# A change to a kernel

A Trainium2 kernel in raw Bass. Each change is traced through the code before it is run; then its result is given, and at the end why.

## The inputs

From the reference program:

~~~python
kernel_name = 'mk_conv_preact_d4_conv_nhwc768_r4_c496a2'
~~~

The reference program's inputs, by name, type and shape:

~~~text
x: float32 [16, 14, 14, 192]
L0_conv_Wx: float32 [576, 192]
L0_conv_bx: float32 [576]
L0_conv_Wh: float32 [576, 192]
L0_conv_bh: float32 [576]
L0_conv_Wp: float32 [192, 192]
L1_conv_qkv_w: float32 [192, 576]
L1_conv_qkv_b: float32 [576]
L1_conv_proj_w: float32 [192, 192]
L1_conv_proj_b: float32 [192]
L1_conv_rel_pos_h: float32 [31, 16]
L1_conv_rel_pos_w: float32 [31, 16]
L2_conv_gate_w: float32 [8, 192]
L2_conv_fc1_w: float32 [8, 512, 192]
L2_conv_fc1_b: float32 [8, 512]
L2_conv_fc2_w: float32 [8, 192, 512]
L2_conv_fc2_b: float32 [8, 192]
L2_conv_w1_w: float32 [512, 192]
L2_conv_w1_b: float32 [512]
L2_conv_w3_w: float32 [512, 192]
L2_conv_w3_b: float32 [512]
L2_conv_w2_w: float32 [192, 512]
L2_conv_w2_b: float32 [192]
L3_conv_qkv_w: float32 [576, 192]
L3_conv_qkv_b: float32 [576]
L3_conv_proj_w: float32 [192, 192]
L3_conv_proj_b: float32 [192]
L3_conv_rel_pos_h: float32 [27, 16]
L3_conv_rel_pos_w: float32 [27, 16]
~~~

## The kernel

This version passes the check below. Parts that the changes do not touch are left out, as marked.

~~~python
import numpy as np
import concourse.bass as bass
from concourse import mybir
from contextlib import ExitStack
f32, f32r = mybir.dt.float32, mybir.dt.float32r
bf16, fp16 = mybir.dt.bfloat16, mybir.dt.float16
ALU = mybir.AluOpType
ACT = mybir.ActivationFunctionType
AXIS = mybir.AxisListType
B, H, W, C = 16, 14, 14, 192
T = H * W
N = B * T
CP, CB = 96, 2
HEADS, HD = 12, 16
PAIRS = HEADS // 2
G, GC = 32, C // 32
E, F = 8, 512
FB = F // 128
TB = 2 * T
NT = N // TB
TH = T // 2
# ... lines 22 to 24 left out
class Scope:
# ... lines 26 to 35 left out
    def sb(self, name, shape, dt=f32):
        return self.stack.enter_context(self.nc.sbuf_tensor(f"{self.tag}_{name}", shape, dt))
    def ps(self, name, banks=1):
        return self.stack.enter_context(self.nc.psum_tensor(f"{self.tag}_{name}", [128, banks, 512], f32))
    def sem(self, name):
        self.sems.append(self.nc.alloc_semaphore(f"{self.tag}_{name}"))
        return self.sems[-1]
class GroupNorm:
    CHUNK = 4
# ... lines 45 to 58 left out
        self.stats, self.mv, self.dev, self.spread, self.mean_g = (bufs[n] for n in ("stats", "mv", "dev", "spread", "mean_g"))
        self.std, self.rstd, self.shift, self.avg, self.eps, self.xn = (bufs[n] for n in ("std", "rstd", "shift", "avg", "eps", "xn"))
        self.x_in, self.avg_in, self.chan, self.chan2, self.mean_ready, self.var_ready = (
            s.sem(n) for n in ("x_in", "avg_in", "chan", "chan2", "mean_ready", "var_ready"))
        self.mean_copied, self.dev_ready, self.dev2, self.spread_ready, self.std_ready, self.rstd_ready = (
            s.sem(n) for n in ("mean_copied", "dev_ready", "dev2", "spread_ready", "std_ready", "rstd_ready"))
        self.shift_ready, self.xn_ready, self.xh_ready, self.eps_ready, self.row_ready = (
            s.sem(n) for n in ("shift_ready", "xn_ready", "xh_ready", "eps_ready", "row_ready"))
# ... lines 67 to 71 left out
    def load(self, sp, x_dram, group_avg):
        sp.dma_start(self.avg[:, :], group_avg).then_inc(self.avg_in, 16)
        for n, loaded in enumerate(self.x_chunk):
            cols = slice(n * self.CHUNK * T, (n + 1) * self.CHUNK * T)
            for k in range(CB):
                sp.dma_start(self.x(k, cols), x_dram[:, k, cols]).then_inc(loaded, 16)
# ... lines 78 to 96 left out
    def normalize(self, dve, between=None):
        dve.wait_ge(self.std_ready, 1)
        dve.reciprocal(self.rstd[:, :, :], self.std[:, :, :]).then_inc(self.rstd_ready, 1)
        dve.wait_ge(self.rstd_ready, 1)
        dve.scalar_tensor_tensor(self.shift[:, :, :].rearrange("p k b -> p (k b)"), self.mean_g[:, :, :].rearrange("p k b -> p (k b)"), -1.0,
                                 self.rstd[:, :, :].rearrange("p k b -> p (k b)"), ALU.mult, ALU.mult).then_inc(self.shift_ready, 1)
        dve.wait_ge(self.shift_ready, 1)
        for b in range(B + 1):
            if b < B:
# ... lines 106 to 113 stand in the diff
                between(b)
    def low(self, eng, b, k):
        cols = slice(b * T, (b + 1) * T)
        eng.wait_ge(self.xh_ready, CB * b + CB)
# ... lines 118 to 129 stand in the diff
        pe.wait_ge(self.avg_in, 16)
        pe.wait_ge(self.chan2, CB * B)
        pe.matmul(mean_sums, self.avg[:, :], self.mv[:, :, :, 0], start=True, stop=True).then_inc(self.mean_ready, 1)
        pe.wait_ge(self.spread_ready, 1)
        pe.matmul(var_sums, self.avg[:, :], self.spread[:, :, :], start=True, stop=True).then_inc(self.var_ready, 1)
    def scalar(self, act, var_sums, between=None):
# ... lines 136 to 139 left out
        for b in range(B):
            for k in range(CB):
                cols = slice(b * T, (b + 1) * T)
# ... lines 143 to 146 left out
def split(eng, whole, high, low, high_ready, low_ready, count):
    eng.tensor_copy(high, whole).then_inc(high_ready, 1)
    eng.wait_ge(high_ready, count + 1)
    eng.tensor_tensor(low, whole, high.bitcast(f32), ALU.subtract).then_inc(low_ready, 1)
def product3(pe, out, wh, wl, xh, xl, start=True, stop=True, blocks=CB):
    terms = [(w, x, k) for k in range(blocks) for w, x in ((wh, xh), (wl, xh), (wh, xl))]
    for n, (w, x, k) in enumerate(terms):
        last = pe.matmul(out, w(k), x(k), start=start and n == 0, stop=stop and n == len(terms) - 1)
    return last
def gru_inputs(nc, x_in, group_avg, x_sb, xh, xl, wx_dram, bx_dram, bh_dram, gates_in, cand_in, ahead):
    with Scope(nc, "gi") as s:
# ... lines 158 to 160 left out
        bx, bh, bias, bias_s = s.sb("bx", [128, 6]), s.sb("bh", [128, 6]), s.sb("bias", [128, 6]), s.sb("bias_s", [128, 6])
        whole = s.sb("whole", [128, 2, TB])
        rest = s.sb("rest", [128, 2, TB])
        ps = s.ps("ps", 4)
        mean_sums, var_sums = (s.ps(n)[:CP, 0, :CB * B] for n in ("mean_sums", "var_sums"))
        norm = GroupNorm(s, lambda k, cols: x_sb[:, k, cols], xh, xl)
# ... lines 167 to 173 left out
        with nc.Block() as block:
            @block.sync
            def _(sp):
# ... lines 177 to 180 left out
                for dst, src in ahead:
                    sp.dma_start(dst, src).then_inc(ahead_in, 16)
# ... lines 183 to 189 stand in the diff
                        dst = [gates_in[:, :, p, j, 2 * n:2 * n + 2] for p in range(3)]
                        pool.wait_ge(p1, g + 1)
                        pool.tensor_tensor(dst[2], view(rest[:, g % 2, :]), dst[1], ALU.subtract).then_inc(p2, 1)
# ... lines 193 to 253 left out
        ident, bhs = s.sb("ident", [128, 128], bf16), s.sb("bhs", [128, 2, B])
# ... lines 255 to 258 left out
        tr, tz, zc, rn, cand, tn, kept, new, half = (s.sb(n, [128, 2, 2 * B]) for n in names)
        ps_r, ps_n, ps_z = s.ps("ps_r", 2), s.ps("ps_n", 2), s.ps("ps_z", 2)
        prep, weights_ready = s.sem("prep"), s.sem("weights_ready")
        most_ready, most_turned, all_ready, spread, scale_ready = (
            s.sem(n) for n in ("most_ready", "most_turned", "all_ready", "spread", "scale_ready"))
# ... lines 264 to 398 left out
        ps = s.ps("ps", 4)
        loaded, summed, added, stored = s.sem("loaded"), s.sem("summed"), s.sem("added"), s.sem("stored")
# ... lines 401 to 445 left out
HALVES = 2 * B
LANES = 128
BLOCKS = (2 * N + E * (LANES - 1)) // LANES
# ... lines 449 to 457 left out
class Arena:
# ... lines 459 to 462 left out
    def place(self, at, *shape, dt=f32):
        self.count += 1
        return self.nc.alloc_sbuf_tensor_at(f"{self.name}_{self.count}", [128, *shape], dt, offset=self.base + 4 * at)
QUADS = HEADS // 4
ROWS = 106
AT_Q, AT_K, AT_V = 4 * N, 6 * N, 8 * N
AT_QKA = AT_V + 2 * B * C
# ... lines 470 to 482 stand in the diff
    LOADS = 12
    with Scope(nc, tag) as s:
# ... lines 485 to 514 stand in the diff
        mean_sums, var_sums = ps[:CP, 0, :CB * B], ps[:CP, 1, :CB * B]
        ident_ready = s.sem("ident_ready")
        sel_in, filled, weights_in, rel_in, const_in, x_in_again = s.sem("sel_in"), s.sem("filled"), s.sem("weights_in"), s.sem("rel_in"), s.sem("const_in"), s.sem("x_in_again")
        w_high, w_low, wv_high, wv_low, wo_high, wo_low, rh_ready, rl_ready = (
            s.sem(n) for n in "w_high w_low wv_high wv_low wo_high wo_low rh_ready rl_ready".split())
        item_summed, item_high, item_low = s.sem("item_summed"), s.sem("item_high"), s.sem("item_low")
        rel_summed, rel_high, rel_low = s.sem("rel_summed"), s.sem("rel_high"), s.sem("rel_low")
        v_summed, v_ready, ones_ready, vh_ready, vl_ready = (s.sem(n) for n in "v_summed v_ready ones_ready vh_ready vl_ready".split())
        qk_stored, rel_stored = [s.sem(f"qk{n}_stored") for n in range(QUADS)], s.sem("rel_stored")
# ... lines 524 to 536 stand in the diff
                return tile.rearrange("p (b h w) -> p h b w", b=B, h=H)[:, n:n + 2, :, :]
            return tile.rearrange("p (b h w) -> p w b h", b=B, h=H)[:, n:n + 2, :, :]
        def rel_bank(r):
            return REL0_BANK + r % 2 if r < REL else R_BANK
        def rel_sums(r):
            return ps[:56, rel_bank(r), :448].rearrange("p (u b w) -> p u b w", u=2, b=B)
        rel_of_step = {2 * B * quad + at: REL * (quad + 1) + j for quad in range(QUADS - 1) for j, at in enumerate(REL_STEPS)}
# ... lines 544 to 570 stand in the diff
                    for part in range(2):
                        sp.dma_start(qk_dram[quad, part, :, cols].bitcast(f32), qk_of(quad)[:, part, cols].bitcast(f32)).then_inc(qk_stored[quad], 16)
                def store_rel(quad, which):
                    sp.wait_ge(rel_low, REL * quad + 7 * which + 7)
                    for part in range(2):
                        sp.dma_start(rel_dram[quad, 2 * part + which, :, :].bitcast(f32),
                                     rel_tile(REL * quad + 7 * which)[64 * part:64 * part + 56, :].bitcast(f32)).then_inc(rel_stored, 16)
                def load(p, half):
                    quad, at = divmod(p, 2)
                    cols = slice(half * N // 2, (half + 1) * N // 2)
                    if p == 0:
                        sp.wait_ge(filled, 2)
                    else:
                        sp.wait_ge(t_summed, B * (p - 1) + B // 2 * (half + 1))
                    sp.wait_ge(qk_stored[quad], 64)
                    sp.wait_ge(rel_stored, 64 * (quad + 1))
                    def move(dst, row, src):
                        rows = src.shape[1]
                        sp.dma_start(dst[row:row + rows, :, cols].bitcast(f32), src[:, :, cols].rearrange("h r n -> r h n").bitcast(f32)).then_inc(half_in[half], 16)
                    qk = qk_dram[quad].rearrange("c (g h a r) n -> c g a h r n", g=2, h=2, a=2)[:, at]
                    rel = rel_dram[quad].rearrange("c (g h r) n -> c g h r n", g=2, h=2)[:, at]
                    for row, part in ((0, 0), (16, 1), (32, 0)):
                        move(q, row, qk[part, 0])
                    for row, part in ((0, 0), (16, 0), (32, 1)):
                        move(k, row, qk[part, 1])
                    for kind in range(3):
                        move(q, 48 + 14 * kind, rel[kind])
# ... lines 598 to 647 stand in the diff
                    quad, n = divmod(c, NT)
                    cols = slice(n * TB, (n + 1) * TB)
                    if quad == 0:
                        norm.await_images(pe, 2 * n + 2)
                    if c >= 4:
                        pe.wait_ge(item_low, c - 3)
                    product3(pe, ps[:, c % 4, :TB], lambda b: wh[:CP + 1, quad, b, :], lambda b: wl[:CP + 1, quad, b, :],
                             lambda b: xh[:, b, cols], lambda b: xl[:, b, cols]).then_inc(item_summed, 1)
# ... lines 656 to 698 left out
                def logits_by_key(g):
# ... lines 700 to 704 left out
                    for head in range(2):
                        for half in range(2):
                            keys = slice(b * T + half * TH, b * T + (half + 1) * TH)
                            last = pe.matmul(ps[:TH, T_BANK + 2 * (g % 2) + head, half * T:half * T + T], k[:ROWS, head, keys],
                                             q[:ROWS, head, queries], start=True, stop=True)
                    last.then_inc(t_summed, 1)
                def weigh_values(g):
                    p, b = divmod(g, B)
                    pe.wait_ge(pl_ready, g + 1)
# ... lines 714 to 729 stand in the diff
                pe.wait_ge(wv_low, 1)
                pe.wait_ge(norm.row_ready, 2)
# ... lines 732 to 746 left out
                for i in range(IMAGES + LAG):
# ... lines 748 to 751 left out
                    if i in rel_of_step:
                        rel(rel_of_step[i])
                    if i >= LAG:
                        weigh_values(i - LAG)
# ... lines 756 to 778 stand in the diff
                    quad, n = divmod(c, NT)
                    if c == NT:
                        norm.await_images(act, B)
# ... lines 782 to 787 stand in the diff
                    act.wait_ge(v_summed, i + 1)
                    act.activation(v[:TH, i, :], ps[:TH, V_BANK + i % 2, :C], ACT.Copy).then_inc(v_ready, 1)
# ... lines 790 to 797 stand in the diff
                    item(n)
# ... lines 799 to 805 stand in the diff
                last_order(item, value)
                for i in range(IMAGES + 2):
                    if 1 <= i <= IMAGES:
                        b = (i - 1) % B
                        act.wait_ge(x_ready, i)
                        act.activation(q[96:98, :, b * T:(b + 1) * T], ps[64:66, R_BANK, :TB].rearrange("p (h t) -> p h t", h=2), ACT.Copy).then_inc(x_copied, 1)
                    if i >= 2:
                        g = i - 2
                        act.wait_ge(t_summed, g + 1)
                        if g >= 4:
                            act.wait_ge(o_summed, g - 3)
                        banks = ps[:TH, T_BANK + 2 * (g % 2):T_BANK + 2 * (g % 2) + 2, :TB]
                        act.activation(ph[:TH, g % 4, :, :], banks, ACT.Exp).then_inc(p_high, 1)
                        if g >= 2:
                            act.wait_ge(pl_ready, g - 1)
# ... lines 821 to 832 stand in the diff
                    quad, n = divmod(c, NT)
                    dve.wait_ge(item_high, c + 1)
                    tile = qk_of(quad)
                    cols = slice(n * TB, (n + 1) * TB)
                    dve.scalar_tensor_tensor(tile[:, 1, cols], ps[:, c % 4, :TB], signs[:, 0:1], tile[:, 0, cols].bitcast(f32),
                                             ALU.mult, ALU.subtract).then_inc(item_low, 1)
                def rel(r):
                    dve.wait_ge(rel_high, r + 1)
                    dve.tensor_tensor(rel_out(r, 64), rel_sums(r), rel_out(r, 0).bitcast(f32), ALU.subtract).then_inc(rel_low, 1)
                def split_values(p, part):
# ... lines 843 to 869 stand in the diff
                norm.await_images(dve, B)
# ... lines 871 to 881 stand in the diff
                                          AXIS.X, ALU.max).then_inc(mx_ready, 1)
                        m = mx[:TH, i % 2, :]
# ... lines 884 to 907 stand in the diff
                            dve.wait_ge(x_in_again, 16)
                            dve.wait_ge(const_in, 32)
                        for m in range(CB):
                            x = xy[:CP, m, y * TB:(y + 1) * TB]
                            dve.wait_ge(y_summed, 2 * y + m + 1)
                            dve.scalar_tensor_tensor(x, ps[:CP, 4 + 2 * (y % 2) + m, :TB], bias[:, m:m + 1], x, ALU.add, ALU.add).then_inc(added, 1)
# ... lines 914 to 916 left out
def route(nc, ins, x_dram, arena, rows_dram, logits, ident, packed, w13, w2s, wh, wl, w2h, w2l):
    CHUNK, SLOTS = 4, 4
    XA, XB, LA, LB = range(4)
    x = arena.place(0, 2, N)
    xn = arena.place(2 * N, 2, 2, T)
    rows = arena.place(2 * N + 4 * T, SLOTS, 2, 128)
    with Scope(nc, "ro") as s:
        stats, mv = s.sb("stats", [128, 2, B, 6]), s.sb("mv", [128, 2, B, 2])
        mean, dev, spread, std, rstd, shift = (s.sb(n, [128, 2, B]) for n in "mean dev spread std rstd shift".split())
        avg, eps = s.sb("avg", [128, 2, 2, 128]), s.sb("eps", [128, 1])
        g = s.sb("g", [128, 2, E])
        ra, rb, rl = s.sb("ra", [128, 128 + 2 * E], f32r), s.sb("rb", [128, E + 128], f32r), s.sb("rl", [64, E + 128], f32r)
        ps = s.ps("ps", 4)
        mean_sums, var_sums = (s.ps(n)[:, 0, :2 * B] for n in ("mean_sums", "var_sums"))
        x_in, const_in = [s.sem(f"x_in{n}") for n in range(B // CHUNK)], s.sem("const_in")
        chan, chan2, eps_ready, mean_ready, mean_copied, dev_ready, dev2, spread_ready, var_ready = (
            s.sem(n) for n in "chan chan2 eps_ready mean_ready mean_copied dev_ready dev2 spread_ready var_ready".split())
        std_ready, rstd_ready, shift_ready, xn_ready, xh_ready = (
            s.sem(n) for n in "std_ready rstd_ready shift_ready xn_ready xh_ready".split())
        la_ready, lb_ready, gate_ready, const_ready = (s.sem(n) for n in "la_ready lb_ready gate_ready const_ready".split())
        turned, even_rows, odd_rows = (s.sem(n) for n in "turned even_rows odd_rows".split())
        ahead_in, high_ready, low_ready = s.sem("ahead_in"), s.sem("high_ready"), s.sem("low_ready")
        stored = [s.sem(f"stored{n}") for n in range(SLOTS)]
# ... lines 940 to 1097 left out
def mixture(nc, ins, x_dram, y_dram, arena, rows_dram, picked_dram, logits, ident, packed, wh, wl, w2h, w2l):
    GATHERS, OUTS, LAG = 6, 4, 5
# ... lines 1100 to 1107 left out
    at = AT_SHARED
# ... lines 1109 to 1117 left out
        const = s.sb("const", [128, 128 + 2 * BLOCKS + 64 + 25 + 64 + 1 + TH])
# ... lines 1119 to 1127 left out
        m1, m2, km, e2, den, w1, w2 = (s.sb(n, [128, HALVES]) for n in "m1 m2 km e2 den w1 w2".split())
        count, blocks_of, base, ends, base_slot = (s.sb(n, [128, E]) for n in "count blocks_of base ends base_slot".split())
        over_steps, before = s.sb("over_steps", [128, E, 25]), s.sb("before", [128, E, E])
        slot, block_no, lane = (s.sb(n, [128, 2, HALVES]) for n in "slot block_no lane".split())
# ... lines 1132 to 1134 left out
        at = 0
# ... lines 1136 to 1140 left out
        ps = s.ps("ps", 8)
# ... lines 1142 to 1145 left out
        const_in, small_in, raw_in = s.sem("const_in"), s.sem("small_in"), [s.sem(f"raw_in{e}") for e in range(E)]
# ... lines 1147 to 1153 left out
        xt_in, stored = [s.sem(f"xt_in{n}") for n in range(3)], [s.sem(f"stored{n}") for n in range(3)]
# ... lines 1155 to 1159 left out
        scaled, mixed, y_turned, added, done = (s.sem(n) for n in "scaled mixed y_turned added done".split())
# ... lines 1161 to 1587 left out
def experts_layer(nc, ins, x_in, y_out, scratch):
    with Scope(nc, "l2") as s:
        arena = Arena(nc, s, "l2_arena", ARENA)
        logits, ident = s.sb("logits", [128, HALVES, 3 * E]), s.sb("ident", [128, 128])
        w13, w2s = arena.place(AT_TILES + 4 * TB, 2, 2, F), arena.place(AT_TILES + 12 * TB, FB, C)
        packed = packed_tile(arena)
        wh, wl = arena.place(AT_SHARED, 2, 2, F, dt=f32r), arena.place(AT_SHARED + 4 * F, 2, F, dt=f32r)
        w2h, w2l = (arena.place(AT_SHARED + 6 * F + n * FB * C, FB, C, dt=f32r) for n in range(2))
        route(nc, ins, x_in, arena, scratch["rows"], logits, ident, packed, w13, w2s, wh, wl, w2h, w2l)
# ... lines 1597 to 1618 stand in the diff
    rows = wqkv[:, :2 * C].reshape(CB, CP, 2, QUADS, 4, HD)
    wqk[:CP] = rows.transpose(1, 3, 0, 4, 2, 5).reshape(CP, QUADS, CB, 128)
    wqk[CP, :, 0] = bqkv[:2 * C].reshape(2, QUADS, 4, HD).transpose(1, 2, 0, 3).reshape(QUADS, 128)
# ... lines 1622 to 1626 left out
    r = np.zeros((4, 2, HD, H + W, 4, H), np.float32)
    for n in range(H):
        for a, table in ((0, rel_h), (H, rel_w)):
# ... lines 1630 to 1637 stand in the diff
    return np.ascontiguousarray(np.moveaxis(a.reshape(*a.shape[:-1], CB, CP), (-1, -2), (0, 1)))
def twice(a):
    return np.stack([a[..., :128], np.concatenate([a[..., 128:], a[..., 128:]], -1)], -2)
def lay_out_experts(a):
# ... lines 1642 to 1649 left out
    tail = w1[:, :, 1].copy()
# ... lines 1651 to 1654 left out
    row = np.arange(128)[:, None]
# ... lines 1656 to 1666 left out
def lay_out(i):
# ... lines 1668 to 1673 left out
    o["bx"] = np.ascontiguousarray(twice(a["L0_conv_bx"].reshape(3, C)).reshape(6, 128).T)
    o["bh"] = np.ascontiguousarray(twice(a["L0_conv_bh"].reshape(3, C)).reshape(6, 128).T)
    o["bhn"] = np.ascontiguousarray(twice(a["L0_conv_bh"][2 * C:]).T)
# ... lines 1677 to 1684 stand in the diff
                               a["L3_conv_rel_pos_h"], a["L3_conv_rel_pos_w"]))
    o.update(lay_out_experts(a))
# ... lines 1687 to 1690 left out
def kernel(**inputs):
# ... lines 1692 to 1695 left out
    ins = {k[3:-5]: nc.dram_tensor(k, v.shape, mybir.dt.from_np(v.dtype), kind="ExternalInput").ap() for k, v in arrays.items()}
# ... lines 1697 to 1700 left out
~~~

## The check

Each version is built for the chip and then run in the instruction-level simulator with its race detector on. The run must end, and the outputs must be finite and agree with the reference within bounds. A version can fail by a data race, a semaphore race, a deadlock, NaN or inf, wrong values, a read of memory that it has not written, or a refusal by the build. The simulator fills memory that was never written with NaN and refuses most reads of bytes that still belong to an earlier tile.

## Change 1, to the kernel above

~~~diff
--- before.py
+++ after.py
@@ -106,8 +106,8 @@
                 if b >= 2:
                     self.await_images(dve, b - 1)
                 for k in (1, 0):
-                    dve.tensor_scalar(self.xn[:, k, b % 2, :], self.x(k, slice(b * T, (b + 1) * T)), self.rstd[:, k, b:b + 1],
-                                      self.shift[:, k, b:b + 1], ALU.mult, ALU.add).then_inc(self.xn_ready, 1)
+                    dve.scalar_tensor_tensor(self.xn[:, k, b % 2, :], self.x(k, slice(b * T, (b + 1) * T)), self.rstd[:, k, b:b + 1],
+                                             self.shift[:, k, b:b + 1].to_broadcast([CP, T]), ALU.mult, ALU.add).then_inc(self.xn_ready, 1)
             if b >= 1:
                 self.low(dve, b - 1, 0)
             if between:
@@ -118,12 +118,12 @@
         eng.wait_ge(self.xn_ready, CB * b + CB)
         eng.tensor_tensor(self.xl[:CP, k, cols], self.xn[:, k, b % 2, :], self.xh[:CP, k, cols].bitcast(f32),
                           ALU.subtract).then_inc(self.low_ready[k], 1)
-    def gpsimd(self, pool):
+    def rows(self, pool):
         if self.one_row:
             pool.memset(self.xh[CP:CP + 1, :, :].bitcast(f32), 1.0).then_inc(self.row_ready, 1)
             pool.wait_ge(self.row_ready, 1)
             pool.memset(self.xl[CP:CP + 1, :, :].bitcast(f32), 0.0).then_inc(self.row_ready, 1)
-            pool.wait_ge(self.row_ready, 2)
+    def lows(self, pool):
         for b in range(B):
             self.low(pool, b, 1)
     def tensor(self, pe, mean_sums, var_sums):
@@ -183,7 +183,7 @@
                 sp.wait_ge(ahead_in, 16 * len(ahead))
             @block.gpsimd
             def _(pool):
-                norm.gpsimd(pool)
+                norm.lows(pool)
                 for n in range(NT):
                     for j in range(4):
                         g = n * 4 + j
@@ -470,13 +470,13 @@
 AT_QKB = AT_QKA + 2 * N
 AT_REL = AT_QKB + 2 * N
 AT_W = AT_REL + 2 * 28 * 56
-AT_VS = AT_W + 2 * (QUADS * CB * 128 + CB * C + CB * C)
-ATTENTION = AT_VS + 2 * B * 2 * 34
-def attention_layer(nc, tag, ins, x_in, y_out, qk_dram, rel_dram):
+AT_VS = AT_W + 2 * (QUADS * CB * 128 + CB * C + QUADS * C)
+ATTENTION = AT_VS + 2 * B * 2 * 33
+def attention_layer(nc, tag, ins, x_in, y_out, qk_dram, rel_dram, sums_dram):
     IMAGES = PAIRS * B
     LAG = 4
     REL = 14
-    REL_STEPS = (1, 2, 4, 5, 7, 8, 10, 11, 13, 14, 16, 17, 19, 20)
+    REL_STEPS = (1, 2, 4, 5, 7, 8, 10, 13, 14, 16, 17, 19, 20, 22)
     S_BANK, R_BANK, T_BANK, O_BANK = 0, 2, 3, 7
     REL0_BANK, V_BANK = 4, 6
     EARLY_V = 16
@@ -485,30 +485,40 @@
         arena = Arena(nc, s, f"{tag}_arena", ATTENTION)
         xh, xl = arena.place(0, CB, N, dt=f32r)[:CP + 1], arena.place(2 * N, CB, N, dt=f32r)[:CP + 1]
         ph, p32, pl = arena.place(0, 4, 2, TB, dt=f32r), arena.place(N, 2, 2, TB), arena.place(N + 4 * TB, 2, 2, TB, dt=f32r)
-        rel_h, rel_w = arena.place(2 * N, N, dt=f32r), arena.place(3 * N, N, dt=f32r)
-        oh, ol = arena.place(2 * N, 2, CB, TB, dt=f32r), arena.place(2 * N + 4 * TB, 2, CB, TB, dt=f32r)
+        rel_tiles = arena.place(2 * N, N, dt=f32r)
+        o_quad = [arena.place(at, N) for at in (3 * N, AT_QKB, AT_QKB + N)]
         x_raw, q = arena.place(AT_Q, CB, N), arena.place(AT_Q, 2, N, dt=f32r)
         rel_h0, rel_w0 = arena.place(AT_Q, N, dt=f32r), arena.place(AT_Q + N, N, dt=f32r)
         k = arena.place(AT_K, 2, N, dt=f32r)
         v = arena.place(AT_V, 2 * B, C)
         qk_a, qk_b = arena.place(AT_QKA, 2, N, dt=f32r), arena.place(AT_QKB, 2, N, dt=f32r)
         w_raw, at = [], AT_QKB
-        for dims in ((QUADS, CB, 128), (CB, C), (28, 56), (CB, CB, CP)):
+        for dims in ((QUADS, CB, 128), (CB, C), (28, 56), (QUADS, CB, CP)):
             w_raw.append(arena.place(at, *dims))
             at += int(np.prod(dims))
-        xy = arena.place(AT_QKB, CB, N)
+        pick_raw = arena.place(at, QUADS, 128)[:64]
+        xy = arena.place(AT_QKA, CB, N)
+        o = arena.place(AT_W, 2, 2, TB)
+        at, tail = AT_Q, []
+        for part in range(3):
+            tail.append(arena.place(at, 2, QUADS, TB, dt=f32 if part == 0 else f32r))
+            at += 2 * QUADS * TB
+        hn, oh, ol = tail
+        den, rec, spread = arena.place(at, 2, TB), arena.place(at + 2 * TB, 2, TB), arena.place(at + 4 * TB, 2, TB, dt=f32r)
         rh, rl = arena.place(AT_REL, 28, 56, dt=f32r), arena.place(AT_REL + 28 * 56, 28, 56, dt=f32r)
         at = AT_W
         w_split = []
-        for dims in ((QUADS, CB, 128), (CB, C), (CB, CB, CP)):
+        for dims in ((QUADS, CB, 128), (CB, C), (QUADS, CB, CP)):
             for part in range(2):
                 w_split.append(arena.place(at, *dims, dt=f32r))
                 at += int(np.prod(dims))
         wh, wl, wvh, wvl, woh, wol = w_split
-        vs = arena.place(AT_VS, 2 * B, 2, 34, dt=f32r)
-        sel, signs, ident, bias = s.sb("sel", [128, T]), s.sb("signs", [128, 1]), s.sb("ident", [128, TH]), s.sb("bias", [CP, CB])
+        vs = arena.place(AT_VS, 2 * B, 2, 33, dt=f32r)
+        const, small = arena.place(AT_VS, T + TH), s.sb("small", [128, CB + 1])
+        sel, ident = const[:, :T], const[:, T:]
+        bias, signs = small[:CP, :CB], small[:, CB:]
+        pick = s.sb("pick", [64, QUADS, 128], f32r)
         mx, mt, ones_at = s.sb("mx", [128, 2, 4]), s.sb("mt", [128, 4, 2], bf16), s.sb("ones_at", [128, TH], bf16)
-        rec, total = s.sb("rec", [128, 4]), s.sb("total", [128, 4, HD])
         ps = s.ps("ps", 8)
         norm = GroupNorm(s, lambda block, cols: x_raw[:CP, block, cols], xh, xl, one_row=True,
                          place=v[:CP, EARLY_V:, :].rearrange("p i c -> p (i c)"))
@@ -524,13 +534,15 @@
         half_in = [s.sem("first_in"), s.sem("second_in")]
         s_summed, mx_ready, mh_ready, ml_ready = (s.sem(n) for n in "s_summed mx_ready mh_ready ml_ready".split())
         x_ready, x_copied, t_summed, p_high, p_ready, pl_ready = (s.sem(n) for n in "x_ready x_copied t_summed p_high p_ready pl_ready".split())
-        o_summed, o_read, o_ready = (s.sem(n) for n in "o_summed o_read o_ready".split())
-        turned, oh_ready, ol_ready, y_summed, added, stored = (s.sem(n) for n in "turned oh_ready ol_ready y_summed added stored".split())
+        o_summed, o_ready, o_free, sums_stored = s.sem("o_summed"), s.sem("o_ready"), [s.sem("even_free"), s.sem("odd_free")], s.sem("sums_stored")
+        den_in, rec_ready, spread_high, spread_low, spread_zero, pick_ready = (s.sem(n) for n in "den_in rec_ready spread_high spread_low spread_zero pick_ready".split())
+        spread_summed, hn_ready, oh_ready, ol_ready, y_summed, added, stored = (
+            s.sem(n) for n in "spread_summed hn_ready oh_ready ol_ready y_summed added stored".split())
         def qk_of(quad):
             return (qk_a, qk_b, qk_a)[quad]
         def rel_tile(r):
             quad, j = divmod(r, REL)
-            return ((rel_h0, rel_w0) if quad == 0 else (rel_h, rel_w))[j // 7]
+            return (rel_h0, rel_w0)[j // 7] if quad == 0 else rel_tiles
         def rel_out(r, low):
             tile, n = rel_tile(r)[low:low + 56, :], 2 * (r % 7)
             if r % REL < 7:
@@ -544,27 +556,25 @@
         def first_order(rel, item):
             for j in range(REL):
                 rel(j)
-                if j % 2 == 1:
-                    item(NT + j // 2)
-            item(2 * NT - 1)
+                if j % 4 == 3:
+                    item(NT + j // 4)
         def last_order(item, value):
-            for n in range(NT):
-                item(2 * NT + n)
-                if n < 4:
-                    for i in range(EARLY_V + 4 * n, EARLY_V + 4 * n + 4):
+            for n in range(2 * NT - 3):
+                item(NT + 3 + n)
+                if n < 8:
+                    for i in range(EARLY_V + 2 * n, EARLY_V + 2 * n + 2):
                         value(i)
         with nc.Block() as block:
             @block.sync
             def _(sp):
-                sp.dma_start(sel[:, :], ins["sel"]).then_inc(sel_in, 16)
                 norm.load(sp, x_in, ins["group_avg"])
                 sp.dma_start(w_raw[0][:CP + 1], ins[tag + "_wqk"]).then_inc(weights_in, 16)
                 sp.dma_start(w_raw[1][:CP + 1], ins[tag + "_wv"]).then_inc(weights_in, 16)
-                sp.dma_start(signs[:, :], ins["signs"]).then_inc(weights_in, 16)
+                sp.dma_start(small[:, :], ins[tag + "_small"]).then_inc(weights_in, 16)
+                sp.dma_start(const[:, :], ins["attention_const"]).then_inc(const_in, 16)
                 sp.dma_start(w_raw[2][:, :, :], ins[tag + "_rel"]).then_inc(rel_in, 16)
-                sp.dma_start(w_raw[3][:CP], ins[tag + "_wo"]).then_inc(rel_in, 16)
-                sp.dma_start(ident[:TH, :], ins["ident98"]).then_inc(const_in, 16)
-                sp.dma_start(bias[:, :], ins[tag + "_bo"]).then_inc(const_in, 16)
+                sp.dma_start(w_raw[3][:, :, :, :], ins[tag + "_wo"]).then_inc(rel_in, 16)
+                sp.dma_start(pick_raw[:, :, :], ins["pick"]).then_inc(const_in, 16)
                 def store_qk(quad, half):
                     sp.wait_ge(item_low, NT * quad + 4 * half + 4)
                     cols = slice(half * N // 2, (half + 1) * N // 2)
@@ -598,50 +608,82 @@
                     move(q, 90, rel[3][:, 0:6])
                     move(q, 98, rel[3][:, 6:14])
                     sp.dma_start(q[96:98, :, cols].bitcast(f32), k[ROWS:ROWS + 2, :, cols].bitcast(f32)).then_inc(half_in[half], 16)
+                def store_products(g):
+                    p, b = divmod(g, B)
+                    sp.wait_ge(o_ready, g + 1)
+                    slot, row = b // 2 % 2, 64 * (p % 2)
+                    cols = slice((b - 1) * T, (b + 1) * T)
+                    for head in range(2):
+                        sp.dma_start(o_quad[p // 2][row + 32 * head:row + 32 * head + 32, cols], o[0:32, slot, head, :]).then_inc(o_free[slot], 16)
+                    sp.dma_start(sums_dram[2 * p:2 * p + 2, cols].rearrange("(a h) n -> a h n", a=1), o[32:33, slot, :, :]).then_inc(sums_stored, 16)
+                def main_step(i):
+                    if i % B == B // 2 + 1 and i // B + 1 < PAIRS:
+                        load(i // B + 1, 0)
+                    if i % B == 1 and B < i < IMAGES:
+                        load(i // B, 1)
+                    if i >= 2 and (i - 1) in rel_of_step and rel_of_step[i - 1] % 7 == 6:
+                        quad, j = divmod(rel_of_step[i - 1], REL)
+                        store_rel(quad, j // 7)
+                    if i == 2 * B + REL_STEPS[-1] + 1:
+                        sp.wait_ge(rel_summed, QUADS * REL)
+                        sp.wait_ge(qk_stored[2], 64)
+                        sp.dma_start(xy[:CP, :, :], x_in).then_inc(x_in_again, 16)
+                    g = i - LAG
+                    if g >= 0 and g % 2 == 1:
+                        store_products(g)
                 store_qk(0, 0)
                 store_qk(0, 1)
                 store_rel(0, 0)
-                store_qk(1, 0)
                 store_rel(0, 1)
                 load(0, 0)
+                store_qk(1, 0)
                 store_qk(1, 1)
                 load(0, 1)
                 store_qk(2, 0)
                 store_qk(2, 1)
-                for quad in range(QUADS):
-                    load(2 * quad + 1, 0)
-                    if quad + 1 < QUADS:
-                        store_rel(quad + 1, 0)
-                    load(2 * quad + 1, 1)
-                    if quad + 1 < QUADS:
-                        store_rel(quad + 1, 1)
-                        if quad == 0:
-                            sp.wait_ge(qk_stored[1], 64)
-                            sp.dma_start(xy[:CP, :, :], x_in).then_inc(x_in_again, 16)
-                        load(2 * quad + 2, 0)
-                        load(2 * quad + 2, 1)
+                for i in range(IMAGES + LAG):
+                    main_step(i)
+                sp.wait_ge(sums_stored, 16 * IMAGES // 2)
                 for n in range(NT):
                     cols = slice(n * TB, (n + 1) * TB)
-                    sp.wait_ge(added, 2 * n + 2)
-                    sp.dma_start(y_out[:, :, cols], xy[:CP, :, cols]).then_inc(stored, 16)
+                    if n >= 2:
+                        sp.wait_ge(rec_ready, n - 1)
+                    sp.dma_start(den[:HEADS, n % 2, :], sums_dram[:, cols]).then_inc(den_in, 16)
+                    if n >= 3:
+                        m = n - 3
+                        sp.wait_ge(added, 2 * m + 2)
+                        sp.dma_start(y_out[:, :, m * TB:(m + 1) * TB], xy[:CP, :, m * TB:(m + 1) * TB]).then_inc(stored, 16)
+                for m in range(NT - 3, NT):
+                    sp.wait_ge(added, 2 * m + 2)
+                    sp.dma_start(y_out[:, :, m * TB:(m + 1) * TB], xy[:CP, :, m * TB:(m + 1) * TB]).then_inc(stored, 16)
                 sp.wait_ge(stored, 16 * NT)
             @block.gpsimd
             def _(pool):
-                pool.memset(vs[:, :, :, 32:34].bitcast(f32), 1.0).then_inc(ones_ready, 1)
-                pool.wait_ge(sel_in, 16)
+                norm.rows(pool)
+                pool.wait_ge(norm.row_ready, 2)
+                pool.wait_ge(rel_in, 32)
+                split(pool, w_raw[2][:, :, :], rh[:, :, :], rl[:, :, :], rh_ready, rl_ready, 0)
+                split(pool, w_raw[3][:, :, :, :], woh[:, :, :, :], wol[:, :, :, :], wo_high, wo_low, 0)
+                pool.wait_ge(wo_low, 1)
+                norm.lows(pool)
+                pool.wait_ge(const_in, 32)
                 for head in range(2):
                     pool.tensor_copy(k[:, head, :].rearrange("p (b t) -> p b t", b=B),
-                                     sel[:, :].rearrange("p (b t) -> p b t", b=1).to_broadcast([128, B, T])).then_inc(filled, 1)
-                pool.wait_ge(rel_in, 32)
-                split(pool, w_raw[2][:, :, :], rh[:, :, :], rl[:, :, :], rh_ready, rl_ready, 0)
-                split(pool, w_raw[3][:CP], woh[:CP], wol[:CP], wo_high, wo_low, 0)
-                norm.gpsimd(pool)
+                                     sel.rearrange("p (b t) -> p b t", b=1).to_broadcast([128, B, T])).then_inc(filled, 1)
+                pool.wait_ge(filled, 2)
+                pool.wait_ge(ident_ready, 1)
+                pool.memset(vs[:, :, :, 32:33].bitcast(f32), 1.0).then_inc(ones_ready, 1)
                 for g in range(IMAGES):
                     pool.wait_ge(p_ready, g + 1)
                     if g >= 2:
                         pool.wait_ge(o_summed, g - 1)
                     pool.tensor_tensor(pl[:TH, g % 2, :, :], p32[:TH, g % 2, :, :], ph[:TH, g % 4, :, :].bitcast(f32),
                                        ALU.subtract).then_inc(pl_ready, 1)
+                for n in range(NT):
+                    pool.wait_ge(oh_ready, n + 1)
+                    if n >= 2:
+                        pool.wait_ge(y_summed, 2 * n - 2)
+                    pool.tensor_tensor(ol[:, n % 2, :, :], hn[:, n % 2, :, :], oh[:, n % 2, :, :].bitcast(f32), ALU.subtract).then_inc(ol_ready, 1)
             @block.tensor
             def _(pe):
                 def item(c):
@@ -714,16 +756,13 @@
                     if b % 4 == 0:
                         pe.wait_ge(vl_ready, 4 * p + b // 4 + 1)
                     if g >= 1:
-                        pe.wait_ge(o_read, 2 * g)
-                    for half in range(2):
-                        for head in range(2):
-                            at = (2 * half + head) * 34
-                            for keys in range(2):
-                                cols = slice(keys * T + half * TH, keys * T + half * TH + TH)
-                                pe.matmul(ps[:TH, O_BANK, at:at + 34], ph[:TH, g % 4, head, cols], vs[:TH, 2 * b + keys, head, :],
-                                          start=keys == 0, stop=False)
-                                last = pe.matmul(ps[:TH, O_BANK, at:at + 34], pl[:TH, g % 2, head, cols], vs[:TH, 2 * b + keys, head, :],
-                                                 start=False, stop=keys == 1)
+                        pe.wait_ge(o_ready, g)
+                    for head in range(2):
+                        out = ps[:33, O_BANK, head * T:head * T + T]
+                        for keys in range(2):
+                            cols = slice(keys * T, keys * T + T)
+                            pe.matmul(out, vs[:TH, 2 * b + keys, head, :], ph[:TH, g % 4, head, cols], start=keys == 0, stop=False)
+                            last = pe.matmul(out, vs[:TH, 2 * b + keys, head, :], pl[:TH, g % 2, head, cols], start=False, stop=keys == 1)
                     last.then_inc(o_summed, 1)
                 norm.tensor(pe, mean_sums, var_sums)
                 pe.wait_ge(w_low, 1)
@@ -756,23 +795,24 @@
                     if 1 <= i <= IMAGES:
                         logits_by_key(i - 1)
                 pe.wait_ge(wo_low, 1)
+                pe.wait_ge(pick_ready, 1)
+                pe.wait_ge(spread_zero, 1)
                 for n in range(NT + 1):
                     if n < NT:
-                        pe.wait_ge(o_ready, min(IMAGES, IMAGES - B + 2 * n + 2))
-                        if n >= 2:
-                            pe.wait_ge(ol_ready, 2 * n - 2)
-                        for c in range(CB):
-                            for j in range(4):
-                                last = pe.transpose(ps[:CP, 2 * (n % 2) + c, j * TH:j * TH + TH], v[:TH, 4 * n + j, c * CP:c * CP + CP], ident[:TH, :])
-                            last.then_inc(turned, 1)
+                        pe.wait_ge(spread_low, n + 1)
+                        if n >= 1:
+                            pe.wait_ge(hn_ready, QUADS * n)
+                        for c in range(QUADS):
+                            last = pe.matmul(ps[:, c, :TB], pick[:, c, :], spread[:64, n % 2, :], start=True, stop=True)
+                        last.then_inc(spread_summed, 1)
                     if n >= 1:
                         y = n - 1
-                        pe.wait_ge(ol_ready, 2 * y + 2)
+                        pe.wait_ge(ol_ready, y + 1)
                         if y >= 2:
                             pe.wait_ge(added, 2 * y - 2)
                         for m in range(CB):
-                            product3(pe, ps[:CP, 4 + 2 * (y % 2) + m, :TB], lambda c: woh[:CP, c, m, :], lambda c: wol[:CP, c, m, :],
-                                     lambda c: oh[:CP, y % 2, c, :], lambda c: ol[:CP, y % 2, c, :]).then_inc(y_summed, 1)
+                            product3(pe, ps[:CP, 4 + 2 * (y % 2) + m, :TB], lambda c: woh[:, c, m, :], lambda c: wol[:, c, m, :],
+                                     lambda c: oh[:, y % 2, c, :], lambda c: ol[:, y % 2, c, :], blocks=QUADS).then_inc(y_summed, 1)
             @block.scalar
             def _(act):
                 def item(c):
@@ -782,6 +822,8 @@
                     if c == 2 * NT:
                         act.wait_ge(rel_summed, REL)
                         act.wait_ge(qk_stored[0], 64)
+                    if c == 0:
+                        act.wait_ge(weights_in, 48)
                     act.wait_ge(item_summed, c + 1)
                     act.activation(qk_of(quad)[:, 0, n * TB:(n + 1) * TB], ps[:, c % 4, :TB], ACT.Copy, scale=signs[:, 0:1]).then_inc(item_high, 1)
                 def value(i):
@@ -790,8 +832,8 @@
                 def rel(r):
                     if r == 0:
                         norm.await_images(act, B)
-                    if r == 2 * REL:
-                        act.wait_ge(rel_stored, 128)
+                    if r >= REL and r % 7 == 0 and r > REL:
+                        act.wait_ge(rel_stored, 32 * (r // 7))
                     act.wait_ge(rel_summed, r + 1)
                     act.activation(rel_out(r, 0), rel_sums(r), ACT.Copy).then_inc(rel_high, 1)
                 def first_items(n):
@@ -799,7 +841,6 @@
                     if n < 4:
                         for i in range(4 * n, 4 * n + 4):
                             value(i)
-                act.wait_ge(weights_in, 48)
                 norm.scalar(act, var_sums, lambda n: first_items(n - 1) if n >= 1 else None)
                 first_items(NT - 1)
                 first_order(rel, item)
@@ -821,12 +862,20 @@
                         act.activation(p32[:TH, g % 2, :, :], banks, ACT.Exp).then_inc(p_ready, 1)
                     if i in rel_of_step:
                         rel(rel_of_step[i])
-                for n in range(NT):
-                    if n >= 2:
-                        act.wait_ge(y_summed, 2 * n - 2)
-                    for c in range(CB):
-                        act.wait_ge(turned, 2 * n + c + 1)
-                        act.activation(oh[:CP, n % 2, c, :], ps[:CP, 2 * (n % 2) + c, :TB], ACT.Copy).then_inc(oh_ready, 1)
+                for n in range(NT + 1):
+                    if n < NT:
+                        act.wait_ge(rec_ready, n + 1)
+                        if n == 0:
+                            act.wait_ge(spread_zero, 1)
+                        if n >= 2:
+                            act.wait_ge(spread_summed, n - 1)
+                        act.activation(spread[:HEADS, n % 2, :], rec[:HEADS, n % 2, :], ACT.Copy).then_inc(spread_high, 1)
+                    if n >= 1:
+                        y = n - 1
+                        act.wait_ge(hn_ready, QUADS * y + QUADS)
+                        if y >= 2:
+                            act.wait_ge(y_summed, 2 * y - 2)
+                        act.activation(oh[:, y % 2, :, :], hn[:, y % 2, :, :], ACT.Copy).then_inc(oh_ready, 1)
             @block.vector
             def _(dve):
                 def item(c):
@@ -843,27 +892,22 @@
                     halves = slice(8 * part, 8 * part + 8)
                     whole = v[:TH, halves, 32 * p:32 * p + 32].rearrange("t i (h d) -> t i h d", h=2)
                     high, low = vs[:TH, halves, :, 0:HD], vs[:TH, halves, :, HD:2 * HD]
-                    dve.tensor_copy(high, whole).then_inc(vh_ready, 1)
+                    dve.tensor_tensor(high, whole, whole, ALU.max).then_inc(vh_ready, 1)
                     dve.wait_ge(vh_ready, 4 * p + part + 1)
                     dve.tensor_tensor(low, whole, high.bitcast(f32), ALU.subtract).then_inc(vl_ready, 1)
-                def read_sums(g):
+                def keep_products(g):
+                    p, b = divmod(g, B)
+                    slot = b // 2 % 2
                     dve.wait_ge(o_summed, g + 1)
-                    if g >= 1:
-                        dve.wait_ge(o_ready, g)
-                    o = ps[:TH, O_BANK, :136].rearrange("p (n d) -> p n d", n=4)
-                    dve.reciprocal(rec[:TH, :], o[:, :, 32]).then_inc(o_read, 1)
-                    dve.tensor_reduce(total[:TH, :, :], o[:, :, 0:2 * HD].rearrange("p n (c d) -> p n d c", c=2), AXIS.X, ALU.add).then_inc(o_read, 1)
-                def divide(g):
-                    p, b = divmod(g, B)
-                    dve.wait_ge(o_read, 2 * g + 2)
-                    dve.tensor_tensor(v[:TH, 2 * b:2 * b + 2, 32 * p:32 * p + 32].rearrange("t a (h d) -> t a h d", h=2),
-                                      total[:TH, :, :].rearrange("t (a h) d -> t a h d", a=2),
-                                      rec[:TH, :].rearrange("t (a h d) -> t a h d", a=2, d=1).to_broadcast([TH, 2, 2, HD]), ALU.mult).then_inc(o_ready, 1)
+                    if b % 2 == 0 and g >= 4:
+                        dve.wait_ge(o_free[slot], 32 * (g // 4))
+                    dve.tensor_copy(o[:33, slot, :, b % 2 * T:b % 2 * T + T], ps[:33, O_BANK, :TB].rearrange("p (h t) -> p h t", h=2)).then_inc(o_ready, 1)
                 norm.statistics(dve, mean_sums)
                 dve.wait_ge(weights_in, 48)
                 split(dve, w_raw[0][:CP + 1], wh[:CP + 1], wl[:CP + 1], w_high, w_low, 0)
                 split(dve, w_raw[1][:CP + 1], wvh[:CP + 1], wvl[:CP + 1], wv_high, wv_low, 0)
                 dve.wait_ge(const_in, 32)
+                dve.tensor_copy(pick[:, :, :], pick_raw[:, :, :]).then_inc(pick_ready, 1)
                 dve.tensor_copy(ones_at[:TH, :], ident[:TH, :]).then_inc(ident_ready, 1)
                 norm.normalize(dve, lambda b: item(b // 2 - 1) if b >= 2 and b % 2 == 0 and b < B else None)
                 item(NT - 1)
@@ -871,11 +915,10 @@
                 first_order(rel, item)
                 last_order(item, lambda i: None)
                 dve.wait_ge(v_ready, 2 * B)
+                dve.wait_ge(ones_ready, 1)
                 split_values(0, 0)
                 split_values(0, 1)
-                for i in range(IMAGES + LAG + 1):
-                    if i > LAG:
-                        read_sums(i - LAG - 1)
+                for i in range(IMAGES + LAG):
                     if i < IMAGES:
                         dve.wait_ge(s_summed, i + 1)
                         dve.tensor_reduce(mx[:TH, i % 2, :], ps[:TH, S_BANK:S_BANK + 2, :TB].rearrange("p c (h k) -> p c h k", h=2),
@@ -884,24 +927,39 @@
                         dve.wait_ge(mx_ready, i + 1)
                         if i >= 1:
                             dve.wait_ge(x_ready, i)
-                        dve.tensor_copy(mt[:TH, :, 0], m).then_inc(mh_ready, 1)
-                    if i > LAG:
-                        divide(i - LAG - 1)
-                    if i < IMAGES:
+                        dve.tensor_tensor(mt[:TH, :, 0], m, m, ALU.max).then_inc(mh_ready, 1)
                         dve.wait_ge(mh_ready, i + 1)
                         dve.tensor_tensor(mt[:TH, :, 1], m, mt[:TH, :, 0], ALU.subtract).then_inc(ml_ready, 1)
+                    if i >= LAG:
+                        keep_products(i - LAG)
                     if i in rel_of_step:
                         rel(rel_of_step[i])
                     if i % 4 == 2 and i + 6 < IMAGES:
                         split_values((i + 6) // B, (i + 6) % B // 4)
+                dve.memset(spread[:64, :, :].bitcast(f32), 0.0).then_inc(spread_zero, 1)
+                def reciprocals(n):
+                    dve.wait_ge(den_in, 16 * n + 16)
+                    if n >= 2:
+                        dve.wait_ge(spread_low, n - 1)
+                    dve.reciprocal(rec[:HEADS, n % 2, :], den[:HEADS, n % 2, :]).then_inc(rec_ready, 1)
+                def spread_lows(n):
+                    dve.wait_ge(spread_high, n + 1)
+                    dve.tensor_tensor(spread[32:32 + HEADS, n % 2, :], rec[:HEADS, n % 2, :], spread[:HEADS, n % 2, :].bitcast(f32),
+                                      ALU.subtract).then_inc(spread_low, 1)
+                reciprocals(0)
                 for n in range(NT + 1):
                     if n < NT:
+                        spread_lows(n)
+                        if n + 1 < NT:
+                            reciprocals(n + 1)
+                        dve.wait_ge(spread_summed, n + 1)
+                        if n == 0:
+                            dve.wait_ge(o_free[0], 32 * IMAGES // 4)
+                            dve.wait_ge(o_free[1], 32 * IMAGES // 4)
                         if n >= 2:
-                            dve.wait_ge(y_summed, 2 * n - 2)
-                        for c in range(CB):
-                            dve.wait_ge(oh_ready, 2 * n + c + 1)
-                            dve.tensor_tensor(ol[:CP, n % 2, c, :], ps[:CP, 2 * (n % 2) + c, :TB], oh[:CP, n % 2, c, :].bitcast(f32),
-                                              ALU.subtract).then_inc(ol_ready, 1)
+                            dve.wait_ge(ol_ready, n - 1)
+                        for c in range(QUADS):
+                            dve.tensor_tensor(hn[:, n % 2, c, :], ps[:, c, :TB], o_quad[c][:, n * TB:(n + 1) * TB], ALU.mult).then_inc(hn_ready, 1)
                     if n >= 1:
                         y = n - 1
                         if y == 0:
@@ -1597,22 +1655,26 @@
         mixture(nc, ins, x_in, y_out, arena, scratch["rows"], scratch["picked"], logits, ident, packed, wh, wl, w2h, w2l)
 def build(nc, ins, out):
     scratch = {n: nc.dram_tensor(n, sh, f32r if n in ("qk", "rel") else f32, kind="Internal").ap() for n, sh in
-               (("x1", [CP, CB, N]), ("x2", [C, N]), ("x3", [C, N]), ("qk", [QUADS, 2, 128, N]), ("rel", [QUADS, 4, 56, N]),
+               (("x1", [CP, CB, N]), ("x2", [C, N]), ("x3", [C, N]), ("qk", [QUADS, 2, 128, N]), ("rel", [QUADS, 4, 56, N]), ("sums", [HEADS, N]),
                 ("rows", [N, 256]), ("picked", [2 * N + BLOCKS * LANES, C]))}
     def halves(x):
         return x.rearrange("(k p) n -> p k n", k=CB)
     gru_layer(nc, ins, ins["x"], scratch["x1"])
-    attention_layer(nc, "l1", ins, scratch["x1"], halves(scratch["x2"]), scratch["qk"], scratch["rel"])
+    attention_layer(nc, "l1", ins, scratch["x1"], halves(scratch["x2"]), scratch["qk"], scratch["rel"], scratch["sums"])
     experts_layer(nc, ins, scratch["x2"], scratch["x3"], scratch)
-    attention_layer(nc, "l3", ins, halves(scratch["x3"]), out, scratch["qk"], scratch["rel"])
+    attention_layer(nc, "l3", ins, halves(scratch["x3"]), out, scratch["qk"], scratch["rel"], scratch["sums"])
 def selectors():
     k = np.arange(T)
     h = (k // W)[None] == np.arange(H)[:, None]
     w = (k % W)[None] == np.arange(W)[:, None]
     sel = np.zeros((128, T), np.float32)
     sel[48:106] = np.concatenate([h, w, h, w[:6], np.full((2, T), -1.0), w[6:]])
-    signs = np.tile(np.repeat(np.array([1.0, HD ** -0.5], np.float32), HD), 4)[:, None]
-    return sel, np.ascontiguousarray(signs)
+    ident = np.zeros((128, TH), np.float32)
+    ident[:TH] = np.eye(TH)
+    pick = np.zeros((64, QUADS, 4, 32), np.float32)
+    for head in range(HEADS):
+        pick[[head, 32 + head], head // 4, head % 4] = 1.0
+    return np.ascontiguousarray(np.concatenate([sel, ident], 1)), pick.reshape(64, QUADS, 128)
 def lay_out_attention(tag, wqkv, bqkv, wo, bo, rel_h, rel_w):
     o = {}
     wqk = np.zeros((CP + 1, QUADS, CB, 128), np.float32)
@@ -1630,8 +1692,11 @@
             for head in range(4):
                 r[head, 0, :, a + n, head, :] = table[n:n + H][::-1].T
     o["_rel"] = r.reshape(128, H + W, 4 * H)
-    o["_wo"] = np.ascontiguousarray(wo.reshape(CB, CP, CB, CP).transpose(1, 0, 2, 3))
-    o["_bo"] = np.ascontiguousarray(bo.reshape(CB, CP).T)
+    w = np.broadcast_to(wo.reshape(QUADS, 4, 1, HD, C), (QUADS, 4, 2, HD, C))
+    o["_wo"] = np.ascontiguousarray(w.reshape(QUADS, 128, CB, CP).transpose(1, 0, 2, 3))
+    o["_small"] = np.zeros((128, CB + 1), np.float32)
+    o["_small"][:CP, :CB] = bo.reshape(CB, CP).T
+    o["_small"][:, CB] = np.tile(np.repeat(np.array([1.0, HD ** -0.5], np.float32), HD), 4)
     return {tag + k: v for k, v in o.items()}
 def channels(a):
     a = np.asarray(a)
@@ -1677,8 +1742,7 @@
     wh = twice(a["L0_conv_Wh"].reshape(3, C, C).transpose(2, 0, 1))
     o["wh"] = np.ascontiguousarray(np.moveaxis(twice(np.moveaxis(wh, 0, -1)), (-1, -2), (0, 1)))
     o["wp"] = np.ascontiguousarray(a["L0_conv_Wp"].T.reshape(C, CB, CP))
-    o["sel"], o["signs"] = selectors()
-    o["ident98"] = np.eye(TH, dtype=np.float32)
+    o["attention_const"], o["pick"] = selectors()
     o.update(lay_out_attention("l1", a["L1_conv_qkv_w"], a["L1_conv_qkv_b"], a["L1_conv_proj_w"], a["L1_conv_proj_b"],
                                a["L1_conv_rel_pos_h"], a["L1_conv_rel_pos_w"]))
     o.update(lay_out_attention("l3", a["L3_conv_qkv_w"].T, a["L3_conv_qkv_b"], a["L3_conv_proj_w"].T, a["L3_conv_proj_b"],
~~~

### Trace

1. The diff, hunk by hunk.
- `normalize`: `tensor_scalar` becomes `scalar_tensor_tensor` with `shift` broadcast.
- `gpsimd` splits into `rows` and `lows`; `gru_inputs` calls only `lows`.
- Arena: `AT_VS` grows, `vs` is 33 wide, `REL_STEPS` moves, `o_quad`, `pick_raw`, `o`, `hn/oh/ol`, `den/rec/spread` and `const` are placed, `xy` moves to `AT_QKA`.
- Semaphores: `o_free[2]`, `sums_stored`, `den_in`, `rec_ready`, `spread_*`, `pick_ready` and `hn_ready` appear.
- `first_order`/`last_order` regroup items; SP gets `store_products`, `main_step` and a tail through `sums_dram`.
- Pool reorders its setup and takes the `ol` subtraction.
- PE makes values stationary in `O_BANK` and spreads reciprocals into banks 0 to 2.
- ACT, DVE, and host arrays follow.

2. Item order. `first_order` calls items at j = 3, 7, 11, giving 8, 9, 10. `last_order` runs n = 0..12, giving 11..23. Values are 16+2n and the next for n<8, ending at 31. All 24 items and 32 values are covered.

3. Is anything overwritten in `const`? It takes 294 words at `AT_VS`, under `vs` (2112 words). Pool copies `sel`, waits `filled` 2 and `ident_ready` 1, then sets the ones. DVE waits `ones_ready` 1 before `split_values`. Readers precede writers.

4. `pick_raw` starts at AT_QKB+768+384+1568+576 = +3296 and holds 384 words, inside part 1 of `qk_b`. DVE copies it before its quad-1 items, and DVE alone writes part 1. ACT's part 0 reaches +3136, over `w_raw[3]`; at `c == NT` it waits for all images, whose block-1 lows follow Pool's `wo_low` wait. This closes.

5. Relative tile reuse. Both halves of quads 1 and 2 share `rel_tiles`. ACT waits `rel_stored` 96, 128, 160 at r = 21, 28, 35; each `store_rel` adds 32, so these are 3, 4 and 5 stores. r=20 falls at step 10, so SP stores at step 11 after `rel_low` 21; r=21 falls at step 13. SP's earlier step 9 needs only `t_summed` 8 and `o_ready` 6. No cycle appears here.

6. Loads. `load(1,0)` comes at i=9, `load(1,1)` at 17, the last at 73 and 81 for p=5. `load(2,0)` at 25 needs `rel_stored` 128, whose last store comes at step 23. `xy` is loaded at step 55 after `rel_summed` 42 and `qk_stored[2]` 64; the last relative product is at step 54.

7. Value products. `out = ps[:33, O_BANK, head*T:...]`, stationary `vs[:TH, ..., :]` is 98 x 33, and moving `ph` is 98 x 196. Head 0's group ends before head 1's `start=True` clears bank bits, so the partial sums survive: a PSUM start flag clears bits and not data, as the Trainium skill's PSUM page states. PE waits `o_ready` g before refilling the bank. Rows 0..15 are high products, 16..31 low, and 32 the denominator. An odd stationary width of 33 has no rule against it in the Trainium skill, which does not settle the builder's view.

8. `o` takes 1568 words at `AT_W`, over `wh`, `wl` and 32 words of `wvh`. Items and values are finished before `o_summed` 1. `woh` begins at +2304, so it is clear.

9. Who reads a slot of `o`? For g=1, SP waits `o_ready` 2, with slot 0. It issues two DMAs from `o[0:32, slot, head, :]`, each `.then_inc(o_free[slot], 16)`, and then a third, from `o[32:33, slot, :, :]` to `sums_dram`, `.then_inc(sums_stored, 16)`.

10. Who writes slot 0 next? `keep_products(4)`: b=4, slot 2%2 = 0. It waits `o_free[0]` ≥ 32*(4//4) = 32 and copies to `o[:33, 0, :, 0:T]`, which includes row 32. The 32 comes from the two product DMAs alone. The third DMA signals elsewhere.

11. Does another path order that read before the write? `sums_stored` is waited only by SP after the whole main loop, at 16*96//2 = 768. SP's `load` and `store_rel` waits name other semaphores. The third DMA is issued after the first two, so their completion says nothing of it even on one queue; the Trainium skill's DMA page says completion is not FIFO per issuing engine and that the ordering available is the completion semaphore. DVE's write at g=4 and the DMA read of g=1's row 32 are therefore unordered. The same happens at g=6 for slot 1 against g=3, and at every later reuse, such as g=48 against g=45.

12. Would `o_ready` or `o_summed` help? Both come from compute engines and never depend on the sums DMA. The gap stays open.

13. Tail. The sizes hn+oh+ol = 7056, then den, rec and spread at 784 each, end at 9408 = 3N, inside Q and K. DVE's memset of `spread` follows all `o_summed`, hence the last logits reads. Banks 0..2 are rewritten after `hn_ready` 3n. The `hn` slot waits `ol_ready` n-1; `oh` waits `y_summed`; `spread` waits `spread_summed` n-1. `o_quad` reads wait `o_free` 768 each, being 24 stores times 32. `den` reads DRAM after `sums_stored` 768. These close.

14. Setup deadlock. Pool waits `ident_ready` from DVE, set before `normalize`; DVE needs only DMAs and statistics first. DVE waits `ones_ready` after its items, and Pool reaches it after lows fed by `xn_ready`. No cycle shows.

15. Weighing: the only fault found is the sums DMA's read of `o` row 32 against DVE's refill of the slot. It carries no ordering on any schedule, from the first reuse at g=4 of the first attention layer. Values may come out right by timing, but a race detector should report it. The odd width of 33 is a smaller risk of a build refusal. The forecast is a data race.

Verdict before the run: it fails with a data race (chance of passing: 7 in 100).

### Result

The version failed with a data race.

~~~text
RaceCondition: Single-core race (core 0)
WRITE(l1_arena_24_20470) without proper synchronization with prior op READ(l1_arena_24_20470) that updates l1_sums_stored to 16, but this WRITE only waited on l1_sums_stored >= 0. The prior op is SDMA packets on HWDGE queue of SP (qSPDynamicHW) engines 0,1 (#83 on engine 0).
Prior Instruction I-20563 :  SP DMACopy out=[dt.float32@sums_set:[[3136, 2], [1, 1], [1, 392]]] in=[dt.float32@l1_arena_24_20470_set+50176:[[1568, 1], [392, 2], [1, 392]]] queue=qSPDynamicHW mode=Copy oob_is_err=True cce_op=AluOpType.bypass single_packet=False ant_dge_precooked=False  update:S[l1_sums_stored]+=16
Current Instruction I-26192 : DVE TensorCopy wait:S[l1_even_free]>=32 out=[dt.float32@l1_arena_24_20470_set:[[1568, 33], [392, 2], [1, 196]]] in=[dt.float32@l1_ps_set+3584:[[4096, 33], [1, 392]]]  update:S[l1_o_ready]++1
~~~

## Trying a fix

Steps 10 and 11 found it: I-20563, the `sums_stored` DMA, reads `o`, which I-26192 refills after only `l1_even_free` 32. Counting it in `o_free`, 48 per store, cures this. Likewise `den_in` mixes two DMAs in flight; it needs one semaphore per slot.

~~~diff
--- before.py
+++ after.py
@@ -535,6 +535,7 @@
         s_summed, mx_ready, mh_ready, ml_ready = (s.sem(n) for n in "s_summed mx_ready mh_ready ml_ready".split())
         x_ready, x_copied, t_summed, p_high, p_ready, pl_ready = (s.sem(n) for n in "x_ready x_copied t_summed p_high p_ready pl_ready".split())
-        o_summed, o_ready, o_free, sums_stored = s.sem("o_summed"), s.sem("o_ready"), [s.sem("even_free"), s.sem("odd_free")], s.sem("sums_stored")
-        den_in, rec_ready, spread_high, spread_low, spread_zero, pick_ready = (s.sem(n) for n in "den_in rec_ready spread_high spread_low spread_zero pick_ready".split())
+        o_summed, o_ready, o_free = s.sem("o_summed"), s.sem("o_ready"), [s.sem("even_free"), s.sem("odd_free")]
+        den_in = [s.sem("even_den_in"), s.sem("odd_den_in")]
+        rec_ready, spread_high, spread_low, spread_zero, pick_ready = (s.sem(n) for n in "rec_ready spread_high spread_low spread_zero pick_ready".split())
         spread_summed, hn_ready, oh_ready, ol_ready, y_summed, added, stored = (
             s.sem(n) for n in "spread_summed hn_ready oh_ready ol_ready y_summed added stored".split())
@@ -616,5 +617,5 @@
                     for head in range(2):
                         sp.dma_start(o_quad[p // 2][row + 32 * head:row + 32 * head + 32, cols], o[0:32, slot, head, :]).then_inc(o_free[slot], 16)
-                    sp.dma_start(sums_dram[2 * p:2 * p + 2, cols].rearrange("(a h) n -> a h n", a=1), o[32:33, slot, :, :]).then_inc(sums_stored, 16)
+                    sp.dma_start(sums_dram[2 * p:2 * p + 2, cols].rearrange("(a h) n -> a h n", a=1), o[32:33, slot, :, :]).then_inc(o_free[slot], 16)
                 def main_step(i):
                     if i % B == B // 2 + 1 and i // B + 1 < PAIRS:
@@ -644,10 +645,11 @@
                 for i in range(IMAGES + LAG):
                     main_step(i)
-                sp.wait_ge(sums_stored, 16 * IMAGES // 2)
+                for free in o_free:
+                    sp.wait_ge(free, 48 * IMAGES // 4)
                 for n in range(NT):
                     cols = slice(n * TB, (n + 1) * TB)
                     if n >= 2:
                         sp.wait_ge(rec_ready, n - 1)
-                    sp.dma_start(den[:HEADS, n % 2, :], sums_dram[:, cols]).then_inc(den_in, 16)
+                    sp.dma_start(den[:HEADS, n % 2, :], sums_dram[:, cols]).then_inc(den_in[n % 2], 16)
                     if n >= 3:
                         m = n - 3
@@ -901,5 +903,5 @@
                     dve.wait_ge(o_summed, g + 1)
                     if b % 2 == 0 and g >= 4:
-                        dve.wait_ge(o_free[slot], 32 * (g // 4))
+                        dve.wait_ge(o_free[slot], 48 * (g // 4))
                     dve.tensor_copy(o[:33, slot, :, b % 2 * T:b % 2 * T + T], ps[:33, O_BANK, :TB].rearrange("p (h t) -> p h t", h=2)).then_inc(o_ready, 1)
                 norm.statistics(dve, mean_sums)
@@ -939,5 +941,5 @@
                 dve.memset(spread[:64, :, :].bitcast(f32), 0.0).then_inc(spread_zero, 1)
                 def reciprocals(n):
-                    dve.wait_ge(den_in, 16 * n + 16)
+                    dve.wait_ge(den_in[n % 2], 16 * (n // 2) + 16)
                     if n >= 2:
                         dve.wait_ge(spread_low, n - 1)
@@ -955,6 +957,6 @@
                         dve.wait_ge(spread_summed, n + 1)
                         if n == 0:
-                            dve.wait_ge(o_free[0], 32 * IMAGES // 4)
-                            dve.wait_ge(o_free[1], 32 * IMAGES // 4)
+                            dve.wait_ge(o_free[0], 48 * IMAGES // 4)
+                            dve.wait_ge(o_free[1], 48 * IMAGES // 4)
                         if n >= 2:
                             dve.wait_ge(ol_ready, n - 1)
~~~

Each slot refill now waits for all three DMAs of every earlier store in that slot; the next store starts only after the refill, so counts cannot mix. The final count is 24 * 48 = 1152 per slot, for SP and DVE alike. Each `den` slot has one load in flight, and the semaphore total is unchanged. The remaining risk is the tail, and relative tiles after g = 4, which the first fault hid; walking them shows no further gap. Chance of passing: 77 in 100.

The patched version passed the check.

The pass bears out that the third DMA left row 32 unguarded; the patched version was not run on a chip. It cures the fault and undoes nothing of the change; a refill of `o` now also waits for the sums DMA, an overlap the failing version had no right to. The `den_in` split was not run alone, so whether the check would have refused the shared semaphore is not proven. The printed lines show no other place to mend.

## Why change 1 failed

A refill by DVE may start only when every DMA read of the slot's old bytes is ordered before it. Here only the wait on `o_free` could order them. The increments of the two product DMAs, which are issued first, do not vouch for the third; the ordering available, as the DMA page named in step 11 says, is the completion semaphore.

The second rule concerns `den_in`. A wait for a count of DMA increments is safe against an increment it did not count only if that increment is ordered after the wait, or after the increments that it counted. Nothing orders the second `den` load's increments so across the DMA engines, and the same page asks for one semaphore per in-flight slot.

A chip would be exposed too: a late DMA could send another image's denominators. Whether it would be late enough is not run. The earlier passing kernel had neither `o` slots nor this DMA.

The trace in hindsight. Steps 9 to 11 decided it.

Step 13 is false in "These close" for `den`. It tested the DRAM side only. DMAs 0 and 1 are issued with no wait between them and both raise `den_in`, so `den_in` ≥ 16 can be met by parts of both before `den` slot 0 has landed. Step 15's "the only fault found" missed it. The failing run stopped earlier, so this second fault was never shown by a run; the patched version gives each `den` slot its own semaphore, and DVE waits `den_in[n % 2]` for `16 * (n // 2) + 16`.

The patched version keeps the 33-wide `vs`, which settles step 7's doubt about the build.

To carry over. When a change lets several DMAs read one reused slot, count the completion increments behind the wait that guards its refill and require every reader in that count, unless something else orders that reader before the refill. Check also that two DMAs in flight do not share a semaphore whose partial count is waited on, unless the increments left out of the count are ordered after the wait or after the counted ones.
